# A change to a kernel

A Trainium2 kernel in Tile for eight cores. Each change is traced through the code before it is run; then its result is given, and at the end why.

## The inputs

From the reference program:

~~~python
kernel_name = 'mk_conv_attn_hybrid_d2_conv_nhwc768_r4_7e7bc7'
~~~

The reference program's inputs, by name, type and shape, before any split over the cores:

~~~text
x: bfloat16 [8, 32, 32, 192]
L0_conv_qkv_w: bfloat16 [192, 576]
L0_conv_qkv_b: bfloat16 [576]
L0_conv_proj_w: bfloat16 [192, 192]
L0_conv_proj_b: bfloat16 [192]
L0_conv_rel_pos_h: bfloat16 [63, 16]
L0_conv_rel_pos_w: bfloat16 [63, 16]
L1_attn_Wq: bfloat16 [192, 192]
L1_attn_bq: bfloat16 [192]
L1_attn_Wk: bfloat16 [192, 192]
L1_attn_bk: bfloat16 [192]
L1_attn_Wv: bfloat16 [192, 192]
L1_attn_bv: bfloat16 [192]
L1_ffn_W1: bfloat16 [16, 192, 192]
L1_ffn_b1: bfloat16 [16, 192]
L1_ffn_W2: bfloat16 [16, 192, 192]
L1_ffn_b2: bfloat16 [16, 192]
L1_ffn_Wg: bfloat16 [16, 192]
L1_ffn_bg: bfloat16 [16]
~~~

## The kernel

This version passes the check below. Parts that the changes do not touch are left out, as marked.

~~~python
import ml_dtypes
import numpy as np
from contextlib import ExitStack
import concourse.bass as bass
from concourse import mybir
from concourse.kernels.custom_comms.mesh import tile_mesh_allgather_device
BF = mybir.dt.bfloat16
F32 = mybir.dt.float32
U32 = mybir.dt.uint32
ACTF = mybir.ActivationFunctionType
OP = mybir.AluOpType
def input_shard_spec():
    return {"x": (("core_a", "core_b", "hbm"), None, None, None)}
def consts_np():
    c = {}
    c["ident"] = np.eye(128)
    oha = np.zeros((128, 8, 128))
    for kt in range(8):
        for q in range(128):
            m = (q % 4) * 4 + kt % 4
            for j in range(4):
                oha[32 * j + 16 + m, kt, q] = 1.0
# ... lines 23 to 52 left out
GROUP = [list(range(8))]
R_LO, R_HI = 1e-30, 1e25
def kernel(tc, ins, outs):
    nc = tc.nc
    V, S, G, T, SY = nc.vector, nc.scalar, nc.gpsimd, nc.tensor, nc.sync
# ... lines 58 to 60 left out
    with ExitStack() as es:
        cp = es.enter_context(tc.sbuf_pool(name="const", bufs=1))
        big = es.enter_context(tc.sbuf_pool(name="big", bufs=1))
        wk = es.enter_context(tc.sbuf_pool(name="work", bufs=2))
        pp = es.enter_context(tc.sbuf_pool(name="pp", bufs=8))
        up = es.enter_context(tc.psum_pool(name="up", bufs=1))
        mp = es.enter_context(tc.psum_pool(name="mp", bufs=2))
        dp = es.enter_context(tc.tile_pool(name="dp", bufs=1, space=bass.MemoryType.DRAM))
        def sb(name, shape, dt=BF, tag=None):
            return big.tile(shape, dt, name=name, tag=tag or name)
        ph = {"on": True, "n": 0}
        def mtile(shape, dt, name):
            ph["n"] += 1
            if ph["on"] and ph["n"] % 3 == 0:
                return scp.tile(shape, dt, tag="m3", name=name)
            return mp.tile(shape, dt, tag="m", name=name)
        def m32(name="m"):
            return mtile([128, 512], F32, name)
        def m16(name="mb"):
            return mtile([128, 1024], BF, name)
        ses = es.enter_context(ExitStack())
        scp = ses.enter_context(tc.psum_pool(name="scp", bufs=1))
        mses = es.enter_context(ExitStack())
        mses.enter_context(tc.manual_schedule(engines={mybir.EngineType.PE}))
        xsb = sb("xsb", [128, 8, 192])
        xv = x[0].rearrange("h w c -> (h w) c").rearrange("(p t) c -> p t c", p=128)
        def const(name, shape):
            arr = cnp[name].astype(ml_dtypes.bfloat16)
            d = nc.inline_tensor(arr, name="c_" + name)
            t = cp.tile(shape, BF, name="k_" + name)
            return d, t
# ... lines 92 to 112 left out
        gmA = cp.tile([128, 192], F32, name="gmA")
        gmB = cp.tile([64, 192], F32, name="gmB")
# ... lines 115 to 121 left out
        eps5 = cp.tile([128, 1], F32, name="eps5")
        V.memset(eps5[:], 1e-5)
        wtmp = cp.tile([128, 1], F32, name="wtmp")
        S.preload_act_table_set("natural_log_exp_and_others")
        S.activation(wtmp[:], eps5[:], ACTF.Exp)
        ZZ = sb("ZZ", [128, 12288], tag="Z")
        ZA = ZZ[:, 0:8192].rearrange("p (a b c d e) -> p a b c d e", a=8, b=4, c=2, d=4)
        ZB = ZZ[:, 8192:12288].rearrange("p (a b c) -> p a b c", a=32, b=4)
        V.memset(ZZ[:, 8192:12288].bitcast(U32), 0)
        V.memset(ZZ[:, 0:4096].bitcast(U32), 0)
        def pad_alloc(name):
            pa = sb(name + "pA", [128, 3, 4, 32])
            pb = sb(name + "pB", [65, 3, 4, 32])
            G.memset(pa[:].rearrange("p g j c -> p (g j c)").bitcast(U32), 0)
            G.memset(pb[:].rearrange("p g j c -> p (g j c)").bitcast(U32), 0)
            return pa, pb
        def pad_fill(p, a, b, off):
            G.tensor_copy(p[0][:, :, :, 0:16], a[:, off:off + 192].rearrange("p (g j c) -> p g j c", g=3, j=4))
            G.tensor_copy(p[1][:, :, :, 0:16], b[:, off:off + 192].rearrange("p (g j c) -> p g j c", g=3, j=4))
# ... lines 141 to 143 left out
        mhalf = cp.tile([128, 8], F32, name="mhalf")
# ... lines 145 to 152 left out
        KV = sb("KV", [128, 6144], tag="X1")
# ... lines 154 to 161 left out
        ones1 = cp.tile([1, 128], BF, name="ones1")
        G.memset(ones1[:], 1.0)
        px = scp.tile([128, 1024], F32, tag="sc3", name="px")
        xTA = px[:, 0:512].bitcast(BF)
        xTB = px[:, 512:1024].bitcast(BF)
        for tt in range(8):
            T.transpose(xTA[:, tt * 128:(tt + 1) * 128], xsb[:, tt, 0:128], ident[:])
        for tt in range(8):
            T.transpose(xTB[0:64, tt * 128:(tt + 1) * 128], xsb[:, tt, 128:192], ident[:])
        def fill_rel():
            zc = sb("zc", [128, 2048], tag="X2")
            mh = scp.tile([128, 1024], F32, tag="sc2", name="mh")
# ... lines 174 to 191 left out
        stA = wk.tile([128, 2, 6], F32, tag="gst", name="gstA")
        stB = wk.tile([128, 2, 6], F32, tag="gst", name="gstB")
        gs = wk.tile([128, 4], F32, tag="gs", name="gs")
        for h in range(2):
            V.bn_stats(stA[:, h, :], xTA[:, h * 512:h * 512 + 512])
        mvA = wk.tile([128, 2], F32, tag="gmv", name="mvA")
# ... lines 198 to 200 left out
        mvB = wk.tile([128, 2], F32, tag="gmv", name="mvB")
# ... lines 202 to 206 left out
        gps = up.tile([128, 512], F32, tag="u", name="gps")
        T.matmul(gps[:, 0:2], lhsT=gmA[:, 0:128], rhs=gs[:, 0:2], start=True, stop=False)
        T.matmul(gps[:, 0:2], lhsT=gmB[:, 0:128], rhs=gs[0:64, 2:4], start=False, stop=True)
        T.matmul(gps[0:64, 4:6], lhsT=gmA[:, 128:192], rhs=gs[:, 0:2], start=True, stop=False)
        T.matmul(gps[0:64, 4:6], lhsT=gmB[:, 128:192], rhs=gs[0:64, 2:4], start=False, stop=True)
        def norm_coef(n, ps, nm):
            g = wk.tile([128, 2], F32, tag="ngg", name="ngg" + nm)
            V.tensor_copy(g[0:n, :], ps)
            var = wk.tile([128, 1], F32, tag="ngv", name="ngv" + nm)
            V.scalar_tensor_tensor(var[0:n, :], g[0:n, 0:1], g[0:n, 0:1], g[0:n, 1:2], OP.mult, OP.subtract)
            lv = wk.tile([128, 1], F32, tag="ngl", name="ngl" + nm)
            S.activation(lv[0:n, :], var[0:n, :], ACTF.Ln, scale=-1.0, bias=eps5[0:n, :])
            rs = wk.tile([128, 1], F32, tag="ngr", name="ngr" + nm)
            S.activation(rs[0:n, :], lv[0:n, :], ACTF.Exp, scale=-0.5)
            nb = wk.tile([128, 1], F32, tag="ngb", name="ngb" + nm)
            V.scalar_tensor_tensor(nb[0:n, :], g[0:n, 0:1], -1.0, rs[0:n, :], OP.mult, OP.mult)
            return rs, nb
        wm = scp.tile([128, 1024], F32, tag="sc2", name="wm")
        def keep_warm(n, dst=None):
            d = wm if dst is None else dst
            for i in range(n):
                T.matmul(d[:, 0:512], lhsT=ident[:], rhs=w1A[:, 0:512], start=True, stop=True)
        keep_warm(12)
        rsA, nbA = norm_coef(128, gps[:, 0:2], "A")
        rsB, nbB = norm_coef(64, gps[0:64, 4:6], "B")
        for h in range(2):
            c = slice(h * 512, h * 512 + 512)
            V.tensor_scalar(xnA[:, c], xTA[:, c], rsA[:], nbA[:], OP.mult, OP.add)
            S.activation(xnB[0:64, c], xTB[0:64, c], ACTF.Identity, scale=rsB[0:64, :], bias=nbB[0:64, :])
        def q_alloc(nm):
            return [[[sb("%s%d%d%d" % (nm, v, a, b), [128, 3, 512], tag="Q%d%d" % (a, b + 2 * v)) for b in range(2)] for a in range(2)]
                    for v in range(2)]
        Qa = q_alloc("Qa")
        def proj_T(dst_ps, w, g, sA_, sB_, blk):
            c = slice(blk * 512, blk * 512 + 512)
            T.matmul(dst_ps, lhsT=w[0][:, g].rearrange("p j c -> p (j c)"), rhs=sA_[:, c], start=True, stop=False)
            T.matmul(dst_ps, lhsT=w[1][:, g].rearrange("p j c -> p (j c)"), rhs=sB_[:, c], start=False, stop=True)
        def k1(g, blk):
            c = slice(blk * 512, blk * 512 + 512)
            for v in range(2):
                ps = m32("k1ps")
                proj_T(ps[:], wk_[v], g, xnA, xnB, blk)
                V.tensor_tensor(Ka[v][:, g, c], ps[:], oh[v][:, c], OP.add)
        def q1_parts(g, blk, first=False):
            st = {}
            c = slice(blk * 512, blk * 512 + 512)
            ev = S.copy if first else V.tensor_copy
            def p0():
                ps = m32("q1ps")
                proj_T(ps[:], wq, g, xnA, xnB, blk)
                st["q"] = wk.tile([128, 512], BF, tag="qT", name="qT")
                ev(st["q"][:], ps[:])
            def pa(a):
                qT = st["q"]
                ra = m32("ra")
                for tl in range(4):
                    for cc in range(4):
                        lw = ZA[:, blk * 4 + tl, cc, a].rearrange("p j m -> p (j m)")
                        rq = qT[:, tl * 128:(tl + 1) * 128].rearrange("p (h c) -> p c h", c=4)[:, cc, :]
                        ro = ra[:, tl * 128:(tl + 1) * 128].rearrange("p (h c) -> p c h", c=4)[:, cc, :]
                        T.matmul(ro, lhsT=lw, rhs=rq, start=True, stop=True)
                if not first:
                    keep_warm(1, m32("kw"))
                for v in range(2):
                    V.scalar_tensor_tensor(Qa[v][a][blk][:, g, :], qT[:], 0.25, ra[:], OP.mult, OP.add)
                for v in range(2):
                    for j in (1 - v, 3 - v):
                        r = slice(32 * j, 32 * j + 32)
                        (V if first and a == 0 else G).tensor_copy(Qa[v][a][blk][r, g, :], st["w"][r, :])
            def pb():
                qT = st["q"]
                rb = m32("rb")
                for qh in range(32):
                    rq = qT[:].rearrange("p (t q) -> p t q", t=4)[:, :, 4 * qh:4 * qh + 4]
                    ro = rb[:].rearrange("p (t q) -> p t q", t=4)[:, :, 4 * qh:4 * qh + 4]
                    T.matmul(ro, lhsT=ZB[:, qh].rearrange("p j m -> p (j m)"), rhs=rq, start=True, stop=True)
                st["w"] = wk.tile([128, 512], BF, tag="RW", name="RW")
                ev(st["w"][:], rb[:])
            return [p0, pb, lambda: pa(0), lambda: pa(1)]
        def vproj(dst, sA_, sB_, wvA, wvB, t0):
            ps = m32("vps")
            for u in range(2):
                c = slice((t0 + u) * 128, (t0 + u) * 128 + 128)
                o = ps[:, u * 192:u * 192 + 192]
                T.matmul(o, lhsT=sA_[:, c], rhs=wvA, start=True, stop=False)
                T.matmul(o, lhsT=sB_[:, c], rhs=wvB, start=False, stop=True)
            V.tensor_copy(dst[:, t0:t0 + 2, :, 0:16], ps[:, 0:384].rearrange("p (t h c) -> p t h c", t=2, h=12))
        U_all = {}
        done = set()
        class Chain(list):
            rank = (0, 0)
        class Stream:
            def __init__(self):
                self.kind = {}
                self.cur = None
                self.pool = scp
                self.seq = [("sc2", 2, False), ("sc3", 2, True)]
                self.dense = False
                self.warm = (1, 1)
                self.hist = []
                self.ready = []
            def start(self, seq):
                self.flush()
                self.seq = seq
                self.warm = (2, 0)
            def bank(self, u):
                tag, w, _ = self.seq[0]
                if self.cur is None:
                    self.cur = self.pool.tile([128, w * 512], F32, tag=tag, name="sct")
                    self.pt = pp.tile([128, w * 512], BF, tag="P2", name="P")
                    self.units = []
                b = len(self.units)
                self.units.append((u, self.cur[:, b * 512:b * 512 + 512], self.pt[:, b * 512:b * 512 + 512]))
                if len(self.units) == w:
                    self.flush()
            def flush(self):
                if self.cur is None:
                    return
                w = len(self.units) * 512
                scores, scale, _ = self.kind[self.units[0][0][2]]
                if not self.seq[0][2]:
                    keep_warm(self.warm[1 if self.dense else 0], self.cur)
                scores(self.units)
                S.activation(self.pt[:, 0:w], self.cur[:, 0:w], ACTF.Exp, scale=scale)
                self.hist.append(self.units)
                self.cur = None
                end = self.seq[0][2]
                self.seq = self.seq[1:] + self.seq[:1]
                if end:
                    bgd.per += 1
                    bgd.run_urgent()
                    if bgd.two:
                        bgd.light(2)
                        self.emit_av(2)
                        bgd.dr += 1
                        self.dense = bgd.heavy(1 + bgd.dr % 2) > 0
                    else:
                        n = bgd.begin()
                        bgd.run(n // 2)
                        self.emit_av(2)
                        bgd.run(n - n // 2)
            def emit_av(self, keep):
                while len(self.hist) > keep:
                    self.ready += self.hist.pop(0)
                while len(self.ready) >= 4 or (keep == 0 and self.ready):
                    k = self.ready[0][0][2]
                    b = [u for u in self.ready[:4] if u[0][2] == k]
                    self.kind[k][2](b)
                    self.ready = self.ready[len(b):]
            def drain(self):
                self.flush()
                self.emit_av(0)
                bgd.run_urgent()
        class Background:
            def __init__(self):
                self.q = []
                self.credit = 0.0
                self.rate = 0.0
                self.urgent = []
                self.two = False
                self.per = 0
                self.at = {}
                self.L, self.D = [], []
                self.dr = 0
                self.tail = False
                self.alt = False
                self.cur = None
            def ready(self, g):
                k, lag = g
                if k == "slot":
                    return len(free) > lag
                return k in self.at and self.per >= self.at[k] + lag
            def light(self, limit):
                n = 0
                for ch in self.L:
                    if n >= limit:
                        break
                    while ch and isinstance(ch[0], tuple) and self.ready(ch[0]):
                        ch.pop(0)
                    if ch and not isinstance(ch[0], tuple):
                        ch.pop(0)()
                        n += 1
                self.L = [c for c in self.L if c]
            def heavy(self, limit):
                n = 0
                while n < limit:
                    if self.cur is None:
                        c = [ch for ch in self.D if self.ready(ch[0])]
                        if not c:
                            return n
                        self.cur = c[0]
                        self.D.remove(c[0])
                        self.cur.pop(0)
                    self.cur.pop(0)()
                    n += 1
                    if not self.cur:
                        self.cur = None
                return n
            def run_urgent(self):
                u, self.urgent = self.urgent, []
                for f in u:
                    f()
            def add(self, fns, n):
                self.q += list(fns)
                self.rate = len(self.q) / float(max(n, 1))
            def begin(self):
                if not self.q:
                    self.credit = 0.0
                    return 0
                self.credit = min(self.credit + self.rate, 8.0)
                n = min(int(self.credit), 3)
                self.credit -= n
                return n
            def run(self, n):
                while self.q and n > 0:
                    if isinstance(self.q[0], tuple):
                        if self.q[0] not in done:
                            return
                        self.q.pop(0)
                        continue
                    self.q.pop(0)()
                    n -= 1
            def flush(self):
                self.run_urgent()
                while self.q:
                    f = self.q.pop(0)
                    if not isinstance(f, tuple):
                        f()
        free = [("X1", 0), ("X1", 1), ("X2", 0), ("X2", 1)]
        bgd = Background()
        rcall = sb("rcall", [128, 192], F32)
        def norm_o(g, n, U, O, rc, key):
            nt = n // 128
            ub = wk.tile([128, 512], BF, tag="ub", name="ub")
            V.tensor_copy(ub[:, 0:n], U[:, 0:n])
            def rest():
                tp = m16("utp")
                for tl in range(nt):
                    T.transpose(tp[:, tl * 128:(tl + 1) * 128], ub[:, tl * 128:(tl + 1) * 128], ident[:])
                tv = tp[:, 0:n].rearrange("p (t j c) -> p t j c", t=nt, j=4)
                r4 = rc.rearrange("p (t j o) -> p t j o", t=nt, j=4)
                V.reciprocal(r4, tv[:, :, :, 16:17])
                V.tensor_tensor(O[:, 0:nt, g * 64:(g + 1) * 64].rearrange("p t (j c) -> p t j c", j=4),
                                tv[:, :, :, 0:16], r4.to_broadcast([128, nt, 4, 16]), OP.mult)
                done.add(key)
                bgd.at[key] = bgd.per
            bgd.urgent.append(rest)
        FIRST = [(0, 0), (0, 1), (0, 2), (1, 0)]
        def make_av(kind, Va, blocks, Os, rc0):
            U = {}
            st = {"k": 0}
            def av(units):
                for i in range(max(len(u[0][1]) for u in units)):
                    for (u, _, p) in units:
                        j, segs, _k = u
                        if i >= len(segs):
                            continue
                        blk, g, kt = segs[i]
                        off, n = blocks[blk]
                        key = (blk, g)
                        shared = kind == 2 and key in FIRST
                        if key not in U:
                            if kind == 2:
                                if "t" not in st:
                                    st["t"] = up.tile([128, 512], F32, tag="u", name="U2")
                                h = st["k"] % 4
                                st["k"] += 1
                                U[key] = [st["t"][:, h * 128:h * 128 + 128], 0]
                            else:
                                U[key] = [up.tile([128, 512], F32, tag="u", name="U"), 0]
                        ent = U[key]
                        T.matmul(ent[0][32 * j:32 * j + 32, 0:n], lhsT=Va[:, kt, 4 * g + j, :], rhs=p[:, i * n:(i + 1) * n],
                                 start=(kt == 0 and (not shared or key == FIRST[0])), stop=(kt == 7 and (not shared or key == FIRST[-1])))
                        ent[1] += 1
                        if ent[1] == 32 and (not shared or key == FIRST[-1]):
                            for k2 in (FIRST if shared else [key]):
                                b2, gg = k2
                                c = rc0 + (blocks[b2][0] // 128) * 12 + gg * 4 * (n // 128)
                                norm_o(gg, n, U[k2][0], Os[b2], rcall[:, c:c + 4 * (n // 128)], (kind, b2, gg))
                                del U[k2]
            return av
        t1 = sb("t1", [128, 8, 192], F32)
        def layernorm(t, tts, dst):
            n = len(tts)
            mv = wk.tile([128, 4, 2], F32, tag="lmv", name="lmv")
            for i, tt in enumerate(tts):
                st = wk.tile([128, 6], F32, tag="lst", name="lst")
                V.bn_stats(st[:], t[:, tt, :])
                V.bn_aggr(mv[:, i, :], st[:])
            ve = wk.tile([128, 4], F32, tag="lve", name="lve")
            V.tensor_scalar(ve[:, 0:n], mv[:, 0:n, 1], 1e-5, None, OP.add)
            rs = wk.tile([128, 4], F32, tag="lrs", name="lrs")
            G.tensor_tensor(rs[:, 0:n], ve[:, 0:n], mhalf[:, 0:n], OP.pow)
            nb = wk.tile([128, 4], F32, tag="lnb", name="lnb")
            V.scalar_tensor_tensor(nb[:, 0:n], mv[:, 0:n, 0], -1.0, rs[:, 0:n], OP.mult, OP.mult)
            for i, tt in enumerate(tts):
                V.tensor_scalar(dst(i), t[:, tt, :], rs[:, i:i + 1], nb[:, i:i + 1], OP.mult, OP.add)
        def to_T(src, dA, dB, co, nt):
            tp = m16("ttp")
            n = nt * 128
            for tl in range(nt):
                T.transpose(tp[:, tl * 128:(tl + 1) * 128], src(tl)[:, 0:128], ident[:])
            for tl in range(nt):
                T.transpose(tp[0:64, 512 + tl * 128:512 + (tl + 1) * 128], src(tl)[:, 128:192], ident[:])
            c = slice(co, co + n)
            V.tensor_copy(dA[:, c], tp[:, 0:n])
            V.tensor_copy(dB[0:64, c], tp[0:64, 512:512 + n])
        W = {}
        tn = {}
        def post1_parts(blk, O):
            st = {}
            off, n = blocks1[blk]
            nt = n // 128
            t0 = off // 128
            def proj(tp):
                ps = m32("pjp")
                for u in range(2):
                    tl = tp * 2 + u
                    c = slice(tl * 128, tl * 128 + 128)
                    o = ps[:, u * 192:u * 192 + 192]
                    T.matmul(o, lhsT=oTA[:, c], rhs=W["pw"][0][:], start=True, stop=False)
                    T.matmul(o, lhsT=oTB[:, c], rhs=W["pw"][1][:], start=False, stop=True)
                tt = t0 + tp * 2
                V.tensor_tensor(t1[:, tt:tt + 2, :].rearrange("p a b -> p (a b)"), ps[:, 0:384],
                                xsb[:, tt:tt + 2, :].rearrange("p a b -> p (a b)"), OP.add)
            def ln():
                st["tn"] = wk.tile([128, 4, 192], BF, tag="tn", name="tn")
                layernorm(t1, [t0 + i for i in range(nt)], lambda i: st["tn"][:, i, :])
            def fin():
                if blk == 0:
                    tn["A"] = sb("tnA", [128, 1024], tag="xnA")
                    tn["B"] = sb("tnB", [65, 1024], tag="xnB")
                    G.memset(tn["B"][64:65, :], 1.0)
                to_T(lambda tl: st["tn"][:, tl, :], tn["A"], tn["B"], off, nt)
            return ([lambda: to_T(lambda tl: O[:, tl, :], oTA, oTB, 0, nt), lambda: None] + [lambda tp=tp: proj(tp) for tp in range(nt // 2)]
                    + [ln, lambda: None, lambda: None, fin, lambda: None])
        Q2, K2 = {}, {}
        def qk2_parts(blk):
            off, n = blocks1[blk]
            half = off // 512
            def one(g, which):
                if half not in Q2:
                    Q2[half] = sb("Q2_%d" % half, [128, 3, 512], tag="Q0%d" % (half * 2))
                    K2[half] = sb("K2_%d" % half, [128, 3, 512], tag="Q1%d" % (half * 2))
                w, d = (W["k2"], K2) if which == "k" else (W["q2"], Q2)
                ps = m32("qk2")
                c = slice(off, off + n)
                T.matmul(ps[:, 0:n], lhsT=w[0][:, g].rearrange("p j c -> p (j c)"), rhs=tn["A"][:, c], start=True, stop=False)
                T.matmul(ps[:, 0:n], lhsT=w[1][:, g].rearrange("p j c -> p (j c)"), rhs=tn["B"][:, c], start=False, stop=True)
                V.tensor_copy(d[half][:, g, off % 512:off % 512 + n], ps[:, 0:n])
            r = []
            for g in range(3):
                r.append(lambda g=g: one(g, "k"))
                r.append(lambda g=g: one(g, "q"))
                if g == 0:
                    for tp in range(n // 256):
                        r.append(lambda tp=tp: vproj(Va2, tn["A"], tn["B"], W["v2"][0][:], W["v2"][1][:], off // 128 + tp * 2))
            return r
        blocks1 = {0: (0, 512), 1: (512, 256), 2: (768, 256)}
        def scores1(units):
            for i in range(max(len(u[0][1]) for u in units)):
                for (u, o, _) in units:
                    j, segs, _k = u
                    if i >= len(segs):
                        continue
                    blk, g, kt = segs[i]
                    off, n = blocks1[blk]
                    r = slice(64 * (j // 2), 64 * (j // 2) + 64)
                    T.matmul(o[:, i * n:(i + 1) * n], lhsT=Ka[j % 2][r, g, kt * 128:kt * 128 + 128],
                             rhs=Qa[j % 2][kt // 4][off // 512][r, g, off % 512:off % 512 + n], start=True, stop=True)
        O1 = {b: sb("O1_%d" % b, [128, n // 128, 192]) for b, (_, n) in blocks1.items()}
        sm = Stream()
        sm.kind[1] = (scores1, 1.0, make_av(1, Va1, blocks1, O1, 0))
        k1(0, 0)
        keep_warm(3)
# ... lines 582 to 584 left out
        def wload(name, wap, bap):
            a = sb(name + "A", [128, 192])
            b = sb(name + "B", [65, 192])
            SY.dma_start(out=a[:], in_=wap[0:128, :])
            SY.dma_start(out=b[0:64, :], in_=wap[128:192, :])
            SY.dma_start(out=b[64:65, :], in_=bap[:].unsqueeze(0))
            return a, b
        def load_w(n):
            if n[-1] == "1":
                ab = sb(n + "s", [128, 24, 192], tag="X2")
            else:
                ab = sb(n + "s", [128, 12288], tag="Z")[:, 0:4608].rearrange("p (a b) -> p a b", a=24)
            a, b = ab[:, 0:16, :], ab[:, 16:24, :]
            SY.dma_start(out=a, in_=ins[n][:, 0:128, :].rearrange("e h d -> h e d"))
            for hf in range(2):
                SY.dma_start(out=b[64 * hf:64 * hf + 64, :, :], in_=ins[n][8 * hf:8 * hf + 8, 128:192, :].rearrange("e h d -> h e d"))
            return a, b
        def loads2():
# ... lines 603 to 614 left out
            io_d = nc.inline_tensor(np.tile(np.arange(16, dtype=np.float32), (128, 1)), name="c_iota")
            W["iota"] = cp.tile([128, 16], F32, name="iota16")
# ... lines 617 to 622 left out
        xnd = [dp.tile([128, 1024], BF, name="xndA"), dp.tile([64, 1024], BF, name="xndB")]
# ... lines 624 to 628 left out
            def get():
                return W[key]
            def pA(i0):
                ps = m16("wtp")
                fa = get()[0].rearrange("p e d -> p (e d)")
                for u in range(4):
                    T.transpose(ps[:, u * 128:u * 128 + 128], fa[:, (i0 + u) * 128:(i0 + u + 1) * 128], ident[:])
                V.tensor_copy(dst[:, i0:i0 + 4, 0:128], ps[:, 0:512].rearrange("p (a b) -> p a b", a=4))
            def pB(i0):
                ps = m16("wtp")
                fb = get()[1].rearrange("p e d -> p (e d)")
                for u in range(4):
                    T.transpose(ps[:, u * 128:u * 128 + 128], fb[:, (i0 + u) * 128:(i0 + u + 1) * 128], ident[:])
                V.tensor_copy(dst[:].rearrange("p (hf i) c -> p i hf c", hf=2)[:, i0:i0 + 4, :, 128:192],
                              ps[:, 0:512].rearrange("p (i hf c) -> p i hf c", i=4, hf=2))
# ... lines 644 to 646 left out
        def wg_trans():
            ps = m16("wgp")
            T.transpose(ps[:, 0:16], W["wg"][:, 0:128], ident[0:16, 0:16])
            T.transpose(ps[:, 16:32], W["wg"][:, 64:192], ident[0:16, 0:16])
            V.tensor_copy(wgA[:], ps[:, 0:16])
            V.tensor_copy(wgB[:], ps[:, 16:32])
# ... lines 653 to 665 left out
        for blk in range(3):
# ... lines 667 to 670 left out
            for g in range(3):
                if blk == 0:
                    bgd.add(prep[(blk, g)], 7)
                for k0 in range(0, 8, m):
                    for j in (0, 2, 1, 3):
                        sm.bank((j, [(blk, g, kt) for kt in range(k0, k0 + m)], 1))
        blocks2 = {b: (128 * b, 128) for b in range(8)}
        def scores2(units):
            for i in range(max(len(u[0][1]) for u in units)):
                for (u, o, _) in units:
                    j, segs, _k = u
                    if i >= len(segs):
                        continue
                    blk, g, kt = segs[i]
                    off, n = blocks2[blk]
                    r = slice(32 * j, 32 * j + 32)
                    k4 = (kt % 4) * 128
                    T.matmul(o[:, i * n:(i + 1) * n], lhsT=K2[kt // 4][r, g, k4:k4 + 128],
                             rhs=Q2[off // 512][r, g, off % 512:off % 512 + n], start=True, stop=True)
        O2 = {b: sb("O2_%d" % b, [128, n // 128, 192]) for b, (_, n) in blocks2.items()}
        sm.kind[2] = (scores2, float(1.0 / np.sqrt(192.0)), make_av(2, Va2, blocks2, O2, 96))
        sm.flush()
        sm.flush()
        ses.close()
        ph["on"] = False
        ses = es.enter_context(ExitStack())
        scp = ses.enter_context(tc.psum_pool(name="scp2", bufs=1))
        sm.pool = scp
        moe_t = scp.tile([128, 512], F32, tag="moe", name="moe_t")
        sm.start([("sA", 2, False), ("sB", 2, True)])
        moe_ps = moe_t
        rh = sb("rh", [128, 16, 192], tag="KO")
# ... lines 703 to 711 left out
        def ffn(tt, last=False):
            st = {}
            def trans3(src):
                tp = m16("t3")
                for s, c0 in enumerate((0, 128, 64)):
                    T.transpose(tp[:, s * 128:(s + 1) * 128], src[:, c0:c0 + 128], ident[:])
                Sx = wk.tile([128, 3, 128], BF, tag="Sx", name="Sx", bufs=4)
                V.tensor_copy(Sx[:].rearrange("p a b -> p (a b)"), tp[:, 0:384])
                return Sx
# ... lines 721 to 728 left out
                def mul(r, s, par):
                    k = r.stop - r.start
                    V.tensor_tensor(mT[r, :, s, :], Sx[r, s, :].unsqueeze(1).to_broadcast([k, 8, 128]), Mv[r, :, par, :], OP.mult)
# ... lines 732 to 734 left out
                mul(slice(0, 128), 2, 1)
                st["mT"] = mT
                if tt in mout:
                    mout.remove(tt)
            def moe(k0, k1_, Wp, bs):
                mT = st["mT"]
                if k0 == 0:
                    st["ps"] = moe_ps
                    if bgd.tail:
                        bgd.alt = not bgd.alt
                        if bgd.alt:
                            st["ps"] = up.tile([128, 512], F32, tag="u", name="moe_u")
                o = st["ps"][:, 0:192]
                for k in range(k0, k1_):
                    T.matmul(o, lhsT=mT[:, k // 3, k % 3, :], rhs=Wp[:, k, :], start=(k == 0), stop=False)
                if k1_ == 24:
                    free.append(st["slot"])
                    T.matmul(o, lhsT=st["maskT"][:], rhs=bs[:], start=False, stop=True)
            def load_M():
                M = wk.tile([128, 16, 128], BF, tag="M", name="M", bufs=3)
                d = st["md"]
                ts = d.tensor if hasattr(d, "tensor") else d
                SY.dma_start(out=M[:], in_=bass.AP(ts, d.offset, [[0, 128], [128, 16], [1, 128]]))
                st["M"] = M
                mout.append(tt)
                assert len(mout) <= 3
            def a0d():
                V.tensor_tensor(t1[:, tt, :], t1[:, tt, :], O2[tt][:, 0, :], OP.add)
                tx = wk.tile([128, 256], BF, tag="tnx", name="tnx")
                layernorm(t1, [tt], lambda i: tx[:, 0:192])
                V.tensor_copy(tx[:, 192:256], tx[:, 0:64])
                st["tx"] = tx
            def a0p():
                st["S"] = trans3(st["tx"])
            def a1a():
                Sx = st["S"]
                lp = m32("lg")
                o = lp[:, 0:16]
                T.matmul(o, lhsT=Sx[:, 0, :], rhs=wgA[:], start=True, stop=False)
                T.matmul(o, lhsT=Sx[64:128, 2, :], rhs=wgB[64:128, :], start=False, stop=False)
                T.matmul(o, lhsT=ones1[:], rhs=W["bg"][:], start=False, stop=True)
                lg = wk.tile([128, 16], F32, tag="lgs", name="lgs")
                V.tensor_copy(lg[:], o)
                mk = wk.tile([128, 16], BF, tag="mk", name="mk")
                mx = wk.tile([128, 8], F32, tag="mx", name="mx")
                ix = wk.tile([128, 8], U32, tag="ix", name="ix")
                V.max_with_indices(mx[:], ix[:], lg[:])
                xf = wk.tile([128, 1], F32, tag="xf", name="xf")
                V.tensor_copy(xf[:], ix[:, 0:1])
                V.tensor_scalar(mk[:], W["iota"][:], xf[:], None, OP.is_equal)
                st["mk"] = mk
            def a1b():
                mtp = m16("mtp")
                T.transpose(mtp[0:16, 0:128], st["mk"][:], ident[:])
                maskT = wk.tile([16, 128], BF, tag="maskT%d" % tt, name="maskT", bufs=1)
                V.tensor_copy(maskT[:], mtp[0:16, 0:128])
                st["maskT"] = maskT
                if last:
                    M = wk.tile([128, 16, 128], BF, tag="M", name="M", bufs=3)
                    for h in range(2):
                        mb = scp.tile([128, 1024], F32, tag=("sA", "sB")[h], name="mb")
                        for e in range(8):
                            T.matmul(mb[:, e * 128:(e + 1) * 128], lhsT=W["sel"][:, h * 8 + e, :], rhs=maskT[:], start=True, stop=True)
                        S.copy(M[:, h * 8:h * 8 + 8, :].rearrange("p e t -> p (e t)"), mb[:])
                    st["M"] = M
                else:
                    d = dp.tile([16, 128], BF, tag="md%d" % tt, name="md%d" % tt)
                    SY.dma_start(out=d[:], in_=maskT[:])
                    st["md"] = d[:]
                    load_M()
            def m1(k0):
                moe(k0, k0 + 6, W1p, W["b1"])
                if k0 == 18:
                    bgd.at[("h", tt)] = bgd.per
                    if last or bgd.tail:
                        gdone.add(tt)
                        bgd.at[("g", tt)] = bgd.per
                        S.activation(hx[:, tt, 0:192], st["ps"][:, 0:192], ACTF.Gelu)
                        S.activation(hx[:, tt, 192:256], st["ps"][:, 0:64], ACTF.Gelu)
                        st["dup"] = True
                    else:
                        V.tensor_copy(hpre[:, tt, :], st["ps"][:, 0:192])
            def b0():
                if "dup" not in st:
                    (V if bgd.tail else G).tensor_copy(hx[:, tt, 192:256], hx[:, tt, 0:64])
                st["S"] = trans3(hx[:, tt, :])
            def dense(f):
                f.dense = True
                return f
            def m2(k0):
                moe(k0, k0 + 6, W2p, W["b2"])
                if k0 == 18:
                    bgd.at[("r", tt)] = bgd.per
                    V.tensor_tensor(res[:, tt, :], st["ps"][:, 0:192], t1[:, tt, :], OP.add)
            return {"a0d": a0d, "a0p": a0p, "a1a": a1a, "a1b": a1b, "ld": (load_M if not last else nop),
                    "x1": lambda: mask_mult("X1"), "m1": [dense(lambda k0=k0: m1(k0)) for k0 in (0, 6, 12, 18)],
                    "b0": b0, "x2": lambda: mask_mult("X2"), "m2": [dense(lambda k0=k0: m2(k0)) for k0 in (0, 6, 12, 18)]}
        def gelu(t0, t1_):
            S.activation(hx[:, t0:t1_, 0:192], hpre[:, t0:t1_, :], ACTF.Gelu)
        ov = out[:, :, :, :].rearrange("r h w c -> r (h w c)").rearrange("r (p f) -> p r f", p=128)
        def gather(t0, t1_):
            c = slice(t0 * 192, t1_ * 192)
            tile_mesh_allgather_device(tc, every[:, :, c], res[:, t0:t1_, :].rearrange("p t c -> p (t c)"), "R p f -> S p R f",
                                       replica_groups=GROUP)
            SY.dma_start(out=ov[:, :, c], in_=every[:, :, c])
        def merge(*ls):
            r = []
            n = max(len(l) for l in ls)
            for i in range(n):
                for l in ls:
                    if i < len(l):
                        r.append(l[i])
            return r
        def banks(segs):
            for k0 in range(0, len(segs), 4):
                for j in range(4):
                    sm.bank((j, segs[k0:k0 + 4], 2))
        def pairs(first, k0, k1_):
            return [(b, g, kt) for (b, g) in first for kt in range(k0, k1_)]
        F = {t: ffn(t, t == 7) for t in range(8)}
        def mark(f, key):
            def g():
                f()
                bgd.at[key] = bgd.per
            return g
        bgd.add([(1, 2, 2)] + post1_parts(2, O1[2]) + qk2_parts(2), 6)
        banks(pairs(FIRST[:2], 0, 4) + pairs(FIRST[:2], 4, 6))
        banks(pairs(FIRST[2:], 0, 4) + pairs(FIRST[2:], 4, 6))
        bgd.flush()
        bgd.two = True
        sm.warm = (2, 1)
        keep_warm(8, m32("kw"))
        for k in ("go", ("h", -1), ("h", -2), ("r", -1), ("r", -2)):
            bgd.at[k] = bgd.per
        bgd.L.append([wg_trans])
        bgd.D.append([("go", 0)] + wt1)
        bgd.D.append([("go", 0)] + wt2)
        def gelus(c, n):
            for t in range(c, c + n):
                if t in gdone:
                    return
            gelu(c, c + n)
            if not bgd.tail:
                keep_warm(10, m32("kw"))
            for t in range(c, c + n):
                gdone.add(t)
                bgd.at[("g", t)] = bgd.per
        def chain_a(t):
            f = F[t]
            return [((2, t, 2), 0), mark(f["a0d"], ("a0", t)), (("a0", t), 2 if t < 7 else 1), f["a0p"], f["a1a"], mark(f["a1b"], ("m", t)),
                    (("m", t), 3 if t < 7 else 1), ("slot", 0), mark(f["x1"], ("x1", t))]
        def chain_c(t):
            f = F[t]
            return [(("h", t), 0), f["ld"], (("g", t), 2 if t < 4 else 1), f["b0"], ("slot", 0), mark(f["x2"], ("x2", t))]
        def chain_d(t):
            f = F[t]
            d = Chain([(("x1", t), 2)] + f["m1"]), Chain([(("x2", t), 2)] + f["m2"])
            d[0].rank, d[1].rank = (0, t), (1, t)
            return d
        banks(pairs(FIRST, 6, 8))
        for b in range(1, 8):
            t = b - 1
            bgd.L = [chain_a(t)] + bgd.L
            if t in (1, 3):
                bgd.L.append([(("h", t), 1), lambda t=t: gelus(t - 1, 2)])
            bgd.L.append(chain_c(t))
            d1, d2 = chain_d(t)
            bgd.D.append(d1)
            bgd.D.append(d2)
            for g in range(1 if b == 1 else 0, 3):
                banks(pairs([(b, g)], 0, 8))
        sm.drain()
        def flag_sum():
            V.tensor_reduce(bsum[:], badall[:].rearrange("p r f -> p (r f)"), mybir.AxisListType.X, OP.add)
            V.tensor_copy(bsumb[:], bsum[:])
            ps = m32("fl")
            T.matmul(ps[0:1, 0:1], lhsT=bsumb[:], rhs=onesc[:], start=True, stop=True)
            V.tensor_copy(flag[:], ps[0:1, 0:1])
        bgd.tail = True
        F[7]["a0d"]()
        bgd.at[("a0", 7)] = bgd.per
        ok = wk.tile([128, 192], F32, tag="ok", name="ok", bufs=1)
        gsum = wk.tile([128, 1], F32, tag="gsum", name="gsum", bufs=1)
        bad = wk.tile([128, 16], BF, tag="bad", name="bad", bufs=1)
        V.tensor_scalar(ok[:], rcall[:], R_LO, None, OP.is_gt)
        V.scalar_tensor_tensor(ok[:], rcall[:], R_HI, ok[:], OP.is_lt, OP.mult, accum_out=gsum[:])
        V.tensor_scalar(bad[:], gsum[:].to_broadcast([128, 16]), 192.0, None, OP.not_equal)
        badall = wk.tile([128, 8, 16], BF, tag="badall", name="badall", bufs=1)
        tile_mesh_allgather_device(tc, badall[:], bad[:], "R p f -> S p R f", replica_groups=GROUP)
        bsum = wk.tile([128, 1], F32, tag="bsum", name="bsum", bufs=1)
        bsumb = wk.tile([128, 1], BF, tag="bsumb", name="bsumb", bufs=1)
        flag = wk.tile([1, 1], mybir.dt.int32, tag="flag", name="flag", bufs=1)
        onesc = cp.tile([128, 1], BF, name="onesc")
        V.memset(onesc[:], 1.0)
        bgd.L = [chain_a(7)[2:]] + bgd.L
        for t in range(4, 7):
            bgd.L.append([(("h", t), 0), lambda t=t: gelus(t, 1)])
        bgd.L.append(chain_c(7)[2:])
        d1, d2 = chain_d(7)
        bgd.D = sorted(bgd.D + [d1, d2], key=lambda c: c.rank)
        gs_ = [(0, 4), (4, 6)]
        n = 0
        while bgd.L or bgd.D or bgd.cur:
            bgd.per += 1
            n += 1
            assert n < 200
            bgd.light(3)
            bgd.heavy(2 if ("m", 7) in bgd.at and ("x1", 7) not in bgd.at else 1)
            if gs_ and all(("r", t) in bgd.at for t in range(*gs_[0])):
                gather(*gs_.pop(0))
        for g in gs_:
            gather(*g)
        flag_sum()
        gather(6, 8)
        ses.close()
        mses.close()
        fr = nc.values_load(flag[0:1, 0:1])
        with tc.If(fr > 0), ExitStack() as fes:
            scp = fes.enter_context(tc.psum_pool(name="scp3", bufs=1))
            xnA = sb("xnA3", [128, 1024], tag="xnA")
            xnB = sb("xnB3", [65, 1024], tag="xnB")
            G.memset(xnB[64:65, :], 1.0)
            SY.dma_start(out=xnA[:], in_=xnd[0][:])
            SY.dma_start(out=xnB[0:64, :], in_=xnd[1][:])
            eab = sb("eab3", [63, 2048], tag="hx")
            ea, eb = eab[:, 0:1024], eab[:, 1024:2048]
            SY.dma_start(out=ea, in_=e_d["ea"][:])
            SY.dma_start(out=eb, in_=e_d["eb"][:])
            ZZ = sb("ZZ3", [128, 12288], tag="Z")
            ZA = ZZ[:, 0:8192].rearrange("p (a b c d e) -> p a b c d e", a=8, b=4, c=2, d=4)
            ZB = ZZ[:, 8192:12288].rearrange("p (a b c) -> p a b c", a=32, b=4)
            V.memset(ZZ[:].bitcast(U32), 0)
            KV = sb("KV3", [128, 6144], tag="X1")
            Va1 = KV[:, 0:3072].rearrange("p (a b c) -> p a b c", a=8, b=12)
            Ka = [KV[:, 3072:6144].rearrange("p (a b) -> p a b", a=3), sb("KO3", [128, 3, 1024], tag="KO")[:]]
            G.memset(Va1, 1.0)
            Qa = q_alloc("Qb")
            fill_rel()
            for g in range(3):
                for blk in range(2):
                    k1(g, blk)
                    for f in q1_parts(g, blk, True):
                        f()
            for t0 in (0, 2, 4, 6):
                vproj(Va1, xnA, xnB, wvA, wvB, t0)
            def exact(head, tt, score, scale, Va, dst):
                ps = scp.tile([128, 1024], F32, tag="sc2", name="xs")
                for a in range(2):
                    score(ps[:, a * 512:a * 512 + 512], head // 4, slice(32 * (head % 4), 32 * (head % 4) + 32), tt, a)
                mx = wk.tile([128, 1], F32, tag="xmx", name="xmx")
                V.tensor_reduce(mx[:], ps[:], mybir.AxisListType.X, OP.max)
                nm = wk.tile([128, 1], F32, tag="xnm", name="xnm")
                V.tensor_scalar(nm[:], mx[:], -scale, None, OP.mult)
                P = pp.tile([128, 1024], BF, tag="P2", name="xP")
                S.activation(P[:], ps[:], ACTF.Exp, scale=scale, bias=nm[:])
                tp = m16("xtp")
                for kt in range(8):
                    T.transpose(tp[:, kt * 128:kt * 128 + 128], P[:, kt * 128:kt * 128 + 128], ident[:])
                PT = pp.tile([128, 1024], BF, tag="P2", name="xPT")
                V.tensor_copy(PT[:], tp[:])
                o = up.tile([128, 512], F32, tag="u", name="xo")
                for kt in range(8):
                    T.matmul(o[:, 0:32], lhsT=PT[:, kt * 128:kt * 128 + 128], rhs=Va[:, kt, head, :], start=(kt == 0), stop=(kt == 7))
                rc = wk.tile([128, 1], F32, tag="xrc", name="xrc")
                V.reciprocal(rc[:], o[:, 16:17])
                V.tensor_scalar(dst, o[:, 0:16], rc[:], None, OP.mult)
            def xs1(o, g, r, tt, a):
                c = (tt % 4) * 128
                j = r.start // 32
                rr = slice(64 * (j // 2), 64 * (j // 2) + 64)
                T.matmul(o, lhsT=Qa[j % 2][a][tt // 4][rr, g, c:c + 128], rhs=Ka[j % 2][rr, g, a * 512:a * 512 + 512], start=True, stop=True)
            def xs2(o, g, r, tt, a):
                c = (tt % 4) * 128
                T.matmul(o, lhsT=Q2[tt // 4][r, g, c:c + 128], rhs=K2[a][r, g, :], start=True, stop=True)
# ... lines 1009 to 1020 left out
            moe_ps = scp.tile([128, 512], F32, tag="moe", name="moe3")
# ... lines 1022 to 1040 left out
~~~

## The check

Each version is built for the chip and then run in the instruction-level simulator with its race detector on. The run must end, and the outputs must be finite and agree with the reference within bounds. A version can fail by a data race, a semaphore race, a deadlock, NaN or inf, wrong values, a read of memory that it has not written, or a refusal by the build. The simulator fills memory that was never written with NaN and refuses most reads of bytes that still belong to an earlier tile. Tile gives a tile its slot at its first write; tiles of one tag take their slots in the order in which the code first writes them, while other ready work may be reordered; a deadlock over slots is found when the kernel is built.

## Change 1, to the kernel above

~~~diff
--- before.py
+++ after.py
@@ -334,17 +334,16 @@
                 self.seq = self.seq[1:] + self.seq[:1]
                 if end:
                     bgd.per += 1
-                    bgd.run_urgent()
+                    u, bgd.urgent = bgd.urgent, []
+                    self.emit_av(2)
+                    for f in u:
+                        f()
                     if bgd.two:
                         bgd.light(2)
-                        self.emit_av(2)
                         bgd.dr += 1
                         self.dense = bgd.heavy(1 + bgd.dr % 2) > 0
                     else:
-                        n = bgd.begin()
-                        bgd.run(n // 2)
-                        self.emit_av(2)
-                        bgd.run(n - n // 2)
+                        bgd.run(bgd.begin())
             def emit_av(self, keep):
                 while len(self.hist) > keep:
                     self.ready += self.hist.pop(0)
@@ -862,7 +861,7 @@
         banks(pairs(FIRST[2:], 0, 4) + pairs(FIRST[2:], 4, 6))
         bgd.flush()
         bgd.two = True
-        sm.warm = (2, 1)
+        sm.warm = (2, 0)
         keep_warm(8, m32("kw"))
         for k in ("go", ("h", -1), ("h", -2), ("r", -1), ("r", -2)):
             bgd.at[k] = bgd.per
~~~

### Trace

**Step 1. The diff in order.**
- `Stream.flush`, urgent hunk: `bgd.run_urgent()` is replaced by taking the urgent list into `u`, then `self.emit_av(2)`, then the functions in `u`. This touches PE order, PSUM tags "u" and "m", and SBUF tag "ub".
- Same hunk, `bgd.two` branch: `light(2)` now follows `emit_av(2)` and the urgent functions.
- Same hunk, else branch: `bgd.run(n // 2)` and `bgd.run(n - n // 2)` around the AV become one `bgd.run(bgd.begin())` after it.
- `sm.warm` goes from (2, 1) to (2, 0): one filler matmul fewer into the "sA" bank when `dense` is set.

**Step 2. The warm count.** With `dense` true, `keep_warm(0, self.cur)` issues nothing. `scores(self.units)` then makes the first write of the "sA" tile. With two units of four 128-column segments, the scores cover all 1024 columns that the Exp reads. No byte depended on the filler. Closed.

**Step 3. The else branch.** `begin()` is still called once per period, so the number of background items per period before the next scores is unchanged. The `done` gate for `(1, b, g)` is set in `rest()`, which still runs before `bgd.run`. One difference remains: items formerly in the first half now come after that period's AV. Whether a Va1 `vproj` sat there depends on lines 582 to 584 and 653 to 665, which are left out; nothing is concluded from them.

**Step 4. Period arithmetic in kind 2.** `sm.start([("sA", 2, False), ("sB", 2, True)])` gives two flushes of two units per period, four units in all. `banks` issues j = 0..3 for each group of four segments, so one group is one period. `emit_av(2)` leaves two `hist` entries, the current period, and sends the previous period to AV. The AV therefore lags by exactly one period.
- `pairs(FIRST[:2], 0, 4)` plus `4, 6`: 12 segments, periods 1 to 3.
- The same for `FIRST[2:]`: periods 4 to 6.
- `banks(pairs(FIRST, 6, 8))`: 8 segments, periods 7 and 8.
- b = 1, g = 1: periods 9 and 10, then g = 2 and so on, two periods per key.

**Step 5. One norm at a time: is the new order safe?** In kind 1 a key lasts several periods and ends with one `norm_o`. It traces `V.tensor_copy(ub[:, 0:n], U[:, 0:n])` at once and queues `rest`. At the next end the new AV opens a tile of tag "u" (one buffer) and so waits for that copy. The copy needs a slot of "ub" in `wk`, which has `bufs=2`; the previous `rest` was traced periods earlier, so a slot is obtainable with no help from the pending `rest`. PE goes on, then transposes `ub`. This case closes, as does the change from kind 1 to kind 2 at the end of period 2.

**Step 6. The shared norm.** For FIRST the norm waits for `key == FIRST[-1]` to count 32. Key (1, 0) has kt 7 in the last segment of period 8. That AV is traced at the end of period 9. There the loop `for k2 in (FIRST if shared else [key])` calls `norm_o` four times in a row:
- ub1 copies U2 columns 0:128 into slot 0 of "ub".
- ub2 copies columns 128:256 into slot 1.
- ub3 copies columns 256:384 and needs ub1's slot.
- ub4 copies columns 384:512 and needs ub2's slot.

ub1 is last read by the `T.transpose(tp..., ub[...], ident[:])` in its `rest`, which now sits in `bgd.urgent`. Copies ub3 and ub4 cannot start before the transposes of ub1 and ub2 respectively.

**Step 7. End of period 10, previous order.** `run_urgent()` came first: PE transposed ub1 and ub2, the slots came free, ub3 and ub4 were copied and transposed, and only then did `emit_av` write key (1, 1). That order has no cycle.

**Step 8. End of period 10, new order.** `u` holds the four `rest` functions. `emit_av(2)` runs the AV of period 9 first. Key (1, 1) is not in `U`; the first suspicion is that it takes a fresh tile of tag "u".

**Step 9. Correction to step 8.** In kind 2 `if "t" not in st` is false by then, and nothing printed removes "t". Key (1, 1) has `st["k"]` = 4, so h = 0: columns 0:128 of the same tile U2. The question becomes which earlier reads the matmul waits for. By bytes alone it would be ub1's copy only, which needs no pending transpose. But U2 is `[128, 512]` F32, 2048 bytes per partition, exactly one bank. Tile orders any same-bank pair of accesses from two engines within a tensor. The Trainium skill's PSUM page says why: a TensorE write and a VectorE read in one bank and quadrant collide even at disjoint columns. So the (1, 1) matmul must follow all four VectorE copies, ub3's and ub4's included.

**Step 10. Can anything break the cycle?** PE is under `tc.manual_schedule(engines={mybir.EngineType.PE})`, open until `mses.close()`, so its order is the traced order. The (1, 1) matmul precedes the transposes of ub1. The chain is: (1, 1) matmul waits for copy ub3; copy ub3 waits for ub1's slot; ub1's slot waits for ub1's transpose; that transpose stands behind the (1, 1) matmul on PE. Letting VectorE overtake with other work does not help, since the missing item is on PE. `light` and `heavy` at the end of period 9 do not run `urgent`, and `bgd.flush()` was called before periods 7 and 8.

**Step 11. Remaining places.** Later keys each end with one norm, as in step 5. `drain` ends with `emit_av(0)` and `run_urgent()`; its last AV closes one key. `light` after the AV only delays gated chains; `done` and `bgd.at` are still set by `rest` before it.

**Step 12. Weighing.** The cycle in steps 6 to 10 holds on every schedule with PE in traced order, and it runs through a tile slot, so the build's scheduling should report it before any simulation. The remaining doubt is whether the bank-level dependency is drawn as described. The forecast is a deadlock at the first AV after the shared FIRST group.

Verdict before the run: it deadlocks (chance of passing: 8 in 100).

### Result

The version deadlocked.

~~~text
concourse.bass_interp.DeadlockException: Deadlock detected!
Tile ub_2593 (needed by I-2594, InstTensorCopy from kernel.py::440) is waiting for a slot of tag 'ub' (without tag= or offset=, a tile's tag is its name) of pool 'work' (bufs=2); all of that tag's slots are held by ub_2589, ub_2591.
If the tiles on a line above must be live at the same time, raise bufs= for their tag or give some of them another tag.
Core 0, ins I-2596, InstTensorCopy from kernel.py::440 deadlocked waiting for instruction I-2594, InstTensorCopy from kernel.py::440 to start in instruction I-2596
Core 0, ins I-2631, InstMatmult from kernel.py::477 deadlocked waiting for instruction I-2596, InstTensorCopy from kernel.py::440 to complete in instruction I-2631
Core 0, ins I-2631, InstMatmult from kernel.py::477 deadlocked waiting for instruction I-2594, InstTensorCopy from kernel.py::440 to complete in instruction I-2631
Core 0, ins I-2632, InstMatmult from kernel.py::477 deadlocked waiting for instruction I-2631, InstMatmult from kernel.py::477 to start in instruction I-2632
Core 0, ins I-2633, InstMatmult from kernel.py::477 deadlocked waiting for instruction I-2631, InstMatmult from kernel.py::477 to start in instruction I-2633
Core 0, ins I-2633, InstMatmult from kernel.py::477 deadlocked waiting for instruction
~~~

## Trying a fix

Steps 6 to 10 found it. `ub_2589` and `ub_2591` are ub1 and ub2; `ub_2593` with I-2594 is ub3, I-2596 is ub4, and I-2631 is the (1, 1) matmul. The message is cut before the transposes. One shared copy needs only one slot.

~~~diff
--- before.py
+++ after.py
@@ -435,8 +435,9 @@
         bgd = Background()
         rcall = sb("rcall", [128, 192], F32)
-        def norm_o(g, n, U, O, rc, key):
+        def norm_o(g, n, U, O, rc, key, ub=None):
             nt = n // 128
-            ub = wk.tile([128, 512], BF, tag="ub", name="ub")
-            V.tensor_copy(ub[:, 0:n], U[:, 0:n])
+            if ub is None:
+                ub = wk.tile([128, 512], BF, tag="ub", name="ub")
+                V.tensor_copy(ub[:, 0:n], U[:, 0:n])
             def rest():
                 tp = m16("utp")
@@ -479,8 +480,13 @@
                         ent[1] += 1
                         if ent[1] == 32 and (not shared or key == FIRST[-1]):
-                            for k2 in (FIRST if shared else [key]):
+                            us = None
+                            if shared:
+                                us = wk.tile([128, 512], BF, tag="ub", name="ub4")
+                                V.tensor_copy(us[:], st["t"][:])
+                            for x2, k2 in enumerate(FIRST if shared else [key]):
                                 b2, gg = k2
                                 c = rc0 + (blocks[b2][0] // 128) * 12 + gg * 4 * (n // 128)
-                                norm_o(gg, n, U[k2][0], Os[b2], rcall[:, c:c + 4 * (n // 128)], (kind, b2, gg))
+                                norm_o(gg, n, U[k2][0], Os[b2], rcall[:, c:c + 4 * (n // 128)], (kind, b2, gg),
+                                       us[:, x2 * 128:x2 * 128 + 128] if shared else None)
                                 del U[k2]
             return av
~~~

The FIRST keys first reach the AV in list order, so their columns are 0:128 to 384:512 and the four slices match. The single copy waits for no pending transpose; the (1, 1) matmul then waits only for it. No SBUF is added, and later keys norm one at a time. The remaining risk is a fault that the deadlock hid: likely a Va1 projection in the left-out background list that now comes after the AV that reads it. Chance of passing: 77 in 100.

The patched version passed the check.

The run confirms that one copy of the whole bank removes the wait for a second pair of slots, with the AV still ahead of the queued transposes; the patched version was not run on a chip. The patch cures the fault and keeps every line of the change. It gives up the four separate copies, so each transpose of the FIRST group waits for the whole copy. The forecast's risk in left-out lines was a guess, and no such fault showed.

## Why change 1 failed

A tile keeps its slot until its last reader has run. Tiles that are filled before the first of those readers can run therefore need a slot each, or must share one tile. The message states the slot rule, and the bank rule of step 9 comes from Tile. Before the change, `bgd.run_urgent()` protected these lines by tracing the transposes ahead of the next AV.

On a chip. The build stops while the instructions are being ordered, so no program exists and nothing reaches a chip.

The trace in hindsight. The deciding steps 6, 9 and 10 hold.

The recount agrees with step 4: 3 + 3 + 2 periods put key (1, 0), kt 7, in period 8. Its AV follows at the end of period 9, and the blocked matmul of key (1, 1) at the end of period 10.

The doubt left in step 12, whether the bank-level dependency is drawn, is settled: the message shows the matmul waiting for copies of other columns of the bank. Step 3 left the items in unprinted lines open, and step 5's count of kind-1 periods uses an `m` whose definition is left out; neither bears on the failure, and the patched version passed with both as they were.

To carry over. When deferred consumers are moved behind later work on an engine with fixed order, count how many tiles of their tag are filled before the first consumer runs, and compare that with `bufs`. Then check whether the later work waits for those fills, through the same bytes, through a tile slot, or through a shared PSUM bank, even at other columns.
